# A change to a kernel

A Trainium2 kernel in raw Bass. Each change is traced through the code before it is run; then its result is given, and at the end why.

## The inputs

From the reference program:

~~~python
kernel_name = 'mk_vit_tower_cls_d1_tok_img1024_r4_167cc9'
~~~

The reference program's inputs, by name, type and shape:

~~~text
x: float32 [32, 3, 96, 96]
cls_tok: float32 [1, 1, 256]
L0_tok_W: float32 [768, 256]
L0_tok_b: float32 [256]
L0_tok_cls_token: float32 [1, 1, 256]
L0_tok_pos_emb: float32 [37, 256]
L0_attn_qkv_w: float32 [768, 256]
L0_attn_qkv_b: float32 [768]
L0_attn_o_w: float32 [256, 256]
L0_attn_o_b: float32 [256]
L0_attn_q_norm_w: float32 [16]
L0_attn_q_norm_b: float32 [16]
L0_attn_k_norm_w: float32 [16]
L0_attn_k_norm_b: float32 [16]
L0_ffn_w_gate: int32 [768, 256]
L0_ffn_w_up: int32 [768, 256]
L0_ffn_w_down: int32 [256, 768]
~~~

## The kernel

This version passes the check below. Parts that the changes do not touch are left out, as marked.

~~~python
from contextlib import ExitStack
import concourse.bass as bass
from concourse import mybir
from concourse.alu_op_type import AluOpType as ALU
ACT = mybir.ActivationFunctionType
F32 = mybir.dt.float32
F16 = mybir.dt.float16
I32 = mybir.dt.int32
AX = mybir.AxisListType
P = 128
BANK = 512
IMAGES, CH, SIDE, PATCH = 32, 3, 96, 16
GRID = SIDE // PATCH
EMB = 256
KE = EMB // P
TOK = GRID * GRID + 2
FEAT = CH * PATCH * PATCH
KF = FEAT // P
HALF = PATCH // 2
GI = 3
GT = GI * TOK
NG = -(-IMAGES // GI)
LAST_ROWS = (IMAGES - GI * (NG - 1)) * TOK
XIMG = 16
XROWS = XIMG * GRID
XTILES = IMAGES // XIMG
HEADS, HD = 16, 16
QKV = 3 * EMB
HG = 2
HR = P // HG // HD
PAIR = 2 * TOK
NPAIR = HEADS // 2
HID = 768
MT = HID // P
CG = 3
NCH = NG // CG
LN_EPS = 1e-5
RSQRT_MAGIC = float(0x5F3759DF)
NEWTON_TURNS = 3
NEWTON_OPS = 3 * NEWTON_TURNS + 1
QUANT = 1.0 / 127.0
XSCALE = 2.0 ** 11
HSCALE = 2.0 ** -3
class Group:
    def __init__(self, i, c):
        self.n = 2 * i + c
        self.buf = c % 2
        self.turn = i + c // 2
        self.real = not isinstance(self.n, int) or 0 <= self.n < NG
def positive(n):
    return not isinstance(n, int) or n > 0
def vit_kernel(nc, x, cls_tok, w_emb, b_emb, cls_token, pos_emb, qkv_w, qkv_b, o_w, o_b,
               qn_w, qn_b, kn_w, kn_b, w_gate, w_up, w_down, out):
    with ExitStack() as ctx:
        def sb(name, shape, dt=F32):
            return ctx.enter_context(nc.sbuf_tensor(name, shape, dt))
        def sem(name):
            return ctx.enter_context(nc.semaphore(name))
        ident = sb("ident", [P, P])
        ident16 = sb("ident16", [P, P], F16)
        xrow = sb("xrow", [P, XTILES, CH, PATCH, GRID, PATCH])
        xcut = sb("xcut", [P, CH, 2, GRID, HALF * PATCH])
        xpt = sb("xpt", [P, KF, NG * GI, TOK])
        xs = sb("xs", [P, 2, KF, GT])
        wemb = sb("wemb", [P, CH, 2, EMB])
        wqkv_raw = sb("wqkv_raw", [P, QKV // P, EMB])
# ... lines 67 to 90 left out
        ve_qk = sb("ve_qk", [P, 2 * HEADS])
        rstd_qk = sb("rstd_qk", [P, 2, 2 * HEADS])
        newton = sb("newton", [P, 2 * HEADS])
# ... lines 94 to 103 left out
        h2 = sb("h2", [P, NG, EMB])
# ... lines 105 to 110 left out
        x2hi = sb("x2hi", [P, KE, NG * GT], F16)
        x2lo = sb("x2lo", [P, KE, NG * GT], F16)
        wraw = xrow.rearrange("p t c a w b -> p t (c a w b)")[:, 0].bitcast(I32).rearrange("p (n e) -> p n e", n=3)
        w16 = sb("w16", [P, 3, MT * EMB], F16)
        wgt = sb("wgt", [P, KE, HID], F16)
        wut = sb("wut", [P, KE, HID], F16)
        wdt = sb("wdt", [P, MT, EMB], F16)
        sil = sb("sil", [P, 2, CG * GT])
        hf = sb("hf", [P, 2, CG * GT])
        hhi = sb("hhi", [P, 2, CG * GT], F16)
        hlo = sb("hlo", [P, 2, CG * GT], F16)
        def bank(name):
            return ctx.enter_context(nc.psum_tensor(name, [P, BANK], F32))
        score_ps = ctx.enter_context(nc.psum_tensor("score_ps", [P, HG, BANK], F32))
        spare_ps = ctx.enter_context(nc.psum_tensor("spare_ps", [P, 2, BANK], F32))
        ptq_ps0, ptq_ps1, out_ps, emb_ps = bank("ptq_ps0"), bank("ptq_ps1"), bank("out_ps"), bank("emb_ps")
        x_banks = [score_ps[:, 0], score_ps[:, 1], spare_ps[:, 0], spare_ps[:, 1]]
        x_loaded = [sem(f"x_loaded{t}") for t in range(XTILES)]
        wemb_loaded, wqkv_loaded, wo_loaded = sem("wemb_loaded"), sem("wqkv_loaded"), sem("wo_loaded")
# ... lines 130 to 138 left out
        xs_loaded = [sem(f"xs_loaded{b}") for b in range(2)]
# ... lines 140 to 147 left out
        newton_done = sem("newton_done")
        ve_qk_done, rstd_qk_done, qkn_done, qkt_evac = sem("ve_qk_done"), sem("rstd_qk_done"), sem("qkn_done"), sem("qkt_evac")
        max_done, sub_done, exp_done, sum_done = sem("max_done"), sem("sub_done"), sem("exp_done"), sem("sum_done")
        rsum_done, probs_ready, pt_evac, ot_evac = sem("rsum_done"), sem("probs_ready"), sem("pt_evac"), sem("ot_evac")
        h2_kept = sem("h2_kept")
        h2_ready, stats2_done, mv2_done, ve2_done = sem("h2_ready"), sem("stats2_done"), sem("mv2_done"), sem("ve2_done")
        rstd2_done, xn2_done, x2hi_done, x2lo_done = sem("rstd2_done"), sem("xn2_done"), sem("x2hi_done"), sem("x2lo_done")
        w16_ready, fwt_done, fwt_evac = sem("w16_ready"), sem("fwt_done"), sem("fwt_evac")
        gu_done, silu_done, hf_done = sem("gu_done"), sem("silu_done"), sem("hf_done")
        hhi_done, hlo_done, down_done = sem("hhi_done"), sem("hlo_done"), sem("down_done")
        y_ready, y_stored = sem("y_ready"), sem("y_stored")
        out_rows = out.rearrange("b t e -> (b t) e")
        FW_SETS = MT * KE
        FW_BATCH = 4
        QKT_EVACS = 1 + HR
        XT_WP = 3
        XT_BATCHES = KF * (GRID // XT_WP)
        W_BATCHES = (QKV // P) * KE // 4 + KE * KE // 4
        AHEAD, BEHIND = 2, 2
        steady = (NG - AHEAD - BEHIND) // 2
        def x_bank(n):
            return x_banks[n % 4] if n < XT_BATCHES else x_banks[2 + n % 2]
        def slots(eng, run_slot, before_slot):
            for s in range(-AHEAD, BEHIND):
                before_slot.get(s, lambda: None)()
                run_slot(0, s)
            with eng.Fori(0, steady) as i:
                run_slot(i, BEHIND)
                run_slot(i, BEHIND + 1)
            for s in range(BEHIND + 2 * steady, NG + BEHIND):
                run_slot(0, s)
        def x_turned(n):
            return x_bank(n)[:, 0:XT_WP * XROWS].rearrange("p (wp b hp) -> p wp b hp", wp=XT_WP, b=XIMG)
# ... lines 181 to 186 left out
        def _(sp):
            x_dram = x.rearrange("b c (hp p1) w -> b hp c (p1 w)", p1=PATCH)
            xrow_flat = xrow.rearrange("p t c a w b -> p t c (a w b)")
            def load_x(t):
                for c in range(CH):
                    sp.dma_start(xrow_flat[0:XROWS, t, c], x_dram[t * XIMG:(t + 1) * XIMG, :, c]).then_inc(x_loaded[t], 16)
            load_x(0)
            sp.dma_start(wqkv_raw[:], qkv_w.rearrange("(t p) k -> p t k", p=P)).then_inc(wqkv_loaded, 16)
            sp.dma_start(wo_raw[:], o_w.rearrange("(t p) k -> p t k", p=P)).then_inc(wo_loaded, 16)
            w_dram = w_emb.rearrange("(h p c) e -> p h (c e)", h=2, p=P)
            for hh in range(2):
                sp.dma_start(wemb[:, :, hh, :], w_dram[:, hh].rearrange("p (c e) -> p c e", c=CH)).then_inc(wemb_loaded, 16)
            for n, v in enumerate((qn_w, qn_b, kn_w, kn_b)):
                sp.dma_start(lnp[:, n:n + 1], v.partition_broadcast(P // HD).rearrange("r (d a) -> r d a", a=1)).then_inc(cols_loaded, 16)
            load_x(1)
            sp.wait_ge(xcut_ready, KF)
            for n, w in enumerate((w_gate, w_up)):
                sp.dma_start(wraw[:, n].rearrange("p (t k) -> p t k", t=MT), w.rearrange("(t p) k -> p t k", p=P)).then_inc(ffn_loaded[n], 16)
            sp.dma_start(wraw[:, 2].rearrange("p (t k) -> p t k", t=KE), w_down.rearrange("(t p) k -> p t k", p=P)).then_inc(ffn_loaded[2], 16)
            def move_v(g):
                if not g.real:
                    return
                count = g.n + 1
                sp.wait_ge(v_ready, count)
                sp.wait_ge(v2_free, count)
                for im in range(GI):
                    for hp in range(2):
                        sp.dma_start(v2[hp * TOK:(hp + 1) * TOK, g.buf, im, hp * HD:(hp + 1) * HD], vt[im * TOK:(im + 1) * TOK, g.buf, hp]).then_inc(v_moved[g.buf], 16)
            def slot(i, s):
                move_v(Group(i, s + 1))
            slots(sp, slot, {})
            for g in range(NG):
                sp.wait_ge(y_ready, g + 1)
                rows = GT if g < NG - 1 else LAST_ROWS
                sp.dma_start(out_rows[g * GT:g * GT + rows], h2[0:rows, g]).then_inc(y_stored, 16)
            sp.wait_ge(y_stored, 16 * NG)
        @block.gpsimd
        def _(pool):
            nc.gpsimd.memset(ident[:], 0.0).then_inc(ident_zero, 1)
            pool.wait_ge(ident_zero, 1)
            nc.gpsimd.affine_select(out=ident[:], in_=ident[:], compare_op=ALU.not_equal, fill=1.0, base=0,
                                    pattern=[[-1, P]], channel_multiplier=1).then_inc(ident_ready, 1)
            nc.gpsimd.memset(tok_pos[:], 0.0).then_inc(rows_zeroed, 1)
            nc.gpsimd.memset(xpt.rearrange("p k b t -> p k b t")[:, :, IMAGES:NG * GI, :], 0.0)
            nc.gpsimd.memset(xpt[:, :, 0:IMAGES, 0:2], 0.0).then_inc(xpt_zeroed, 1)
            nc.gpsimd.memset(mhalf[:], -0.5).then_inc(consts_ready, 1)
            nc.gpsimd.memset(qm[:], 0.0).then_inc(qm_zeroed, 1)
            for b in range(2):
                nc.gpsimd.memset(v2[:, b], 0.0).then_inc(v2_free, 1)
            pool.wait_ge(rows_zeroed, 1)
            for im in range(GI):
                r = im * TOK
                pool.dma_start(tok_pos[r + 1:r + TOK], pos_emb).then_inc(rows_loaded, 16)
                pool.dma_start(tok_add[r:r + 1], cls_tok.rearrange("a b e -> (a b) e")).then_inc(rows_loaded, 16)
                pool.dma_start(tok_add[r + 1:r + 2], cls_token.rearrange("a b e -> (a b) e")).then_inc(rows_loaded, 16)
                pool.dma_start(tok_add[r + 2:r + TOK], b_emb.partition_broadcast(TOK - 2)).then_inc(rows_loaded, 16)
            pool.dma_start(bqkv[0:GT], qkv_b.partition_broadcast(GT)).then_inc(rows_loaded, 16)
            pool.dma_start(bo[0:GT], o_b.partition_broadcast(GT)).then_inc(rows_loaded, 16)
            def residual(g):
                if not g.real:
                    return
                pool.wait_ge(h_ready, g.n + 1)
                nc.gpsimd.tensor_tensor(h2[0:GT, g.n], h_emb[0:GT, g.buf], bo[0:GT], ALU.add).then_inc(res_ready, 1)
            def rstd_of_tokens(g):
                if not g.real:
                    return
                pool.wait_ge(ve1_done, g.n + 1)
                nc.gpsimd.tensor_tensor(rstd1[0:GT, g.buf:g.buf + 1], ve1[0:GT, g.buf:g.buf + 1],
                                        mhalf[0:GT], ALU.pow).then_inc(rstd1_done, 1)
            def rstd_of_residual(g):
                if not g.real:
                    return
                pool.wait_ge(ve2_done, g.n + 1)
                nc.gpsimd.tensor_tensor(rstd2[0:GT], ve2[0:GT], mhalf[0:GT], ALU.pow).then_inc(rstd2_done, 1)
            def keep_residual(g):
                if not g.real:
                    return
                pool.wait_ge(h2_ready, g.n + 1)
                nc.gpsimd.tensor_copy(h2[0:GT, g.n], hcur[0:GT]).then_inc(h2_kept, 1)
            def norm_qk(g):
                if not g.real:
                    return
                pool.wait_ge(rstd_qk_done, g.n + 1)
                view = qk[0:GT, g.buf].rearrange("p (h d) -> p h d", d=HD)
                nc.gpsimd.tensor_tensor(view, view, rstd_qk[0:GT, g.buf].unsqueeze(2).to_broadcast([GT, 2 * HEADS, HD]),
                                        ALU.mult).then_inc(qkn_done, 1)
            def norm_probs(g):
                if not g.real:
                    return
                pool.wait_ge(rsum_done, g.n + 1)
                view = prob[0:GT, g.buf].rearrange("p j h k -> p (j h) k")
                nc.gpsimd.tensor_tensor(view, view, rsum[0:GT, g.buf].unsqueeze(2).to_broadcast([GT, HEADS, TOK]),
                                        ALU.mult).then_inc(probs_ready, 1)
            pool.wait_ge(rows_loaded, 16 * (4 * GI + 2))
            def slot(i, s):
                rstd_of_tokens(Group(i, s + 2))
                residual(Group(i, s + 2))
                norm_qk(Group(i, s + 1))
                norm_probs(Group(i, s))
                rstd_of_residual(Group(i, s - 1))
                keep_residual(Group(i, s - 1))
            def cast_ffn_weights():
                for w in range(3):
                    pool.wait_ge(ffn_loaded[w], 16)
                    nc.gpsimd.tensor_copy(w16[:, w], wraw[:, w]).then_inc(w16_ready, 1)
            slots(pool, slot, {1: cast_ffn_weights})
        @block.tensor
        def _(pe):
# ... lines 295 to 333 left out
            def turn_xn1(g):
                if not g.real:
                    return
                pe.wait_ge(xn1_done, g.n + 1)
                for k in range(KE):
                    mm = pe.transpose(emb_ps[:, k * GT:(k + 1) * GT], xn1[0:GT, g.buf, k * P:(k + 1) * P], ident[0:GT, 0:GT])
                mm.then_inc(x1t_done, 1)
# ... lines 341 to 402 left out
            def project_out(g):
                if not g.real:
                    return
                pe.wait_ge(ot_evac, g.n + 1)
                for k in range(KE):
                    mm = pe.matmul(out_ps[0:GT, 0:EMB], ot[:, k], wo[:, k], start=(k == 0), stop=(k == KE - 1))
                mm.then_inc(o_done, 1)
            def turn_xn2(g):
                if not g.real:
                    return
                pe.wait_ge(xn2_done, g.n + 1)
                for k in range(KE):
                    mm = pe.transpose(out_ps[:, k * GT:(k + 1) * GT], xn2[0:GT, k * P:(k + 1) * P], ident[0:GT, 0:GT])
                mm.then_inc(x2t_done, 1)
            def slot(i, s):
                embed(Group(i, s + 2))
                turn_probs(Group(i, s - 1))
                turn_xn2(Group(i, s - 2))
                scores(Group(i, s))
                turn_xn1(Group(i, s + 2))
                attend(Group(i, s - 1))
                turn_qk(Group(i, s + 1))
                project_qkv(Group(i, s + 2))
                project_out(Group(i, s - 1))
            def turn_ffn_weights():
                pe.wait_ge(ident16_ready, 1)
                pe.wait_ge(w16_ready, 3)
                for b in range(3 * FW_SETS // FW_BATCH):
# ... lines 431 to 433 left out
                    if b >= 2:
                        pe.wait_ge(fwt_evac, b - 1)
                    for q in range(FW_BATCH):
                        w, n = divmod(b * FW_BATCH + q, FW_SETS)
                        src = w16[:, w, n * P:(n + 1) * P]
                        mm = pe.transpose(spare_ps[:, b % 2].bitcast(F16)[:, q * P:(q + 1) * P], src, ident16[:])
                    mm.then_inc(fwt_done, 1)
            slots(pe, slot, {0: lambda: turn_x(1), 1: turn_ffn_weights})
            pe.wait_ge(sub_done, NG)
            pe.wait_ge(fwt_evac, 3 * FW_SETS // FW_BATCH)
            pe.wait_ge(x2lo_done, NG)
            pe.wait_ge(pt_evac, 2 * NG)
            acc = (ptq_ps0, ptq_ps1, out_ps)
            def gate_up(c, m, groups):
                T = groups * GT
                n = c * MT + m
                if positive(n - 1):
                    pe.wait_ge(hf_done, n - 1)
                for gate_or_up, w in ((score_ps, wgt), (spare_ps, wut)):
                    step = 0
                    for k in range(KE):
                        for part in (x2hi, x2lo):
                            mm = pe.matmul(gate_or_up[:, m % 2, 0:T], w[:, k, m * P:(m + 1) * P], part[:, k, bass.ds(c * (CG * GT), T)],
                                           start=(step == 0), stop=(step == 2 * KE - 1))
                            step += 1
                mm.then_inc(gu_done, 1)
            def down(c, m, groups):
                pe.wait_ge(hhi_done, c * MT + m + 1)
                pe.wait_ge(hlo_done, c * MT + m + 1)
                if m == 0 and positive(c):
                    pe.wait_ge(y_ready, c * CG)
                for q in range(groups):
                    for part in (hhi, hlo):
                        mm = pe.matmul(acc[q][0:GT, 0:EMB], part[:, m % 2, q * GT:(q + 1) * GT], wdt[:, m],
                                       start=(m == 0 and part is hhi), stop=(m == MT - 1 and part is hlo))
                mm.then_inc(down_done, 1)
            def chunk(c, groups):
                for m in range(MT):
                    gate_up(c, m, groups)
                    if m >= 1:
                        down(c, m - 1, groups)
                down(c, MT - 1, groups)
            chunk(0, CG)
            with pe.Fori(1, NCH) as c:
                chunk(c, CG)
            chunk(NCH, NG - NCH * CG)
        @block.scalar
        def _(act):
            def evac_x(t):
                for n in range(t * XT_BATCHES, (t + 1) * XT_BATCHES, 2):
                    act.wait_ge(xt_done, n + 1)
                    nc.scalar.copy(x_patches(n), x_turned(n)).then_inc(xt_evac_act, 1)
            evac_x(0)
            for m in range(4):
                act.wait_ge(wt_done, m + 1)
                nc.scalar.copy(wqkv[:, m // 2, (m % 2) * 3 * P:(m % 2 + 1) * 3 * P], (ptq_ps0, ptq_ps1)[m % 2][:, 0:3 * P]).then_inc(wt_evac, 1)
            for m in range(4, 6):
                act.wait_ge(wt_done, m + 1)
# ... lines 492 to 497 left out
            def load_xs(g):
                if not g.real:
                    return
                if positive(g.n - 1):
                    act.wait_ge(emb_done, g.n - 1)
                act.dma_start(xs[:, g.buf], xpt.rearrange("p k b t -> p k (b t)")[:, :, bass.ds(g.n * GT, GT)]).then_inc(xs_loaded[g.buf], 16)
# ... lines 504 to 511 left out
            def exponentials(g):
                if not g.real:
                    return
                act.wait_ge(sub_done, g.n + 1)
                view = prob[0:GT, g.buf].rearrange("p j h k -> p (j h k)")
                nc.scalar.activation(view, view, ACT.Exp, scale=float(HD) ** -0.5).then_inc(exp_done, 1)
# ... lines 518 to 524 left out
            def evac_x1t(g):
                if not g.real:
                    return
                act.wait_ge(x1t_done, g.n + 1)
                nc.scalar.copy(x1t[:, g.buf], emb_ps[:, 0:KE * GT].rearrange("p (k t) -> p k t", k=KE)).then_inc(x1t_evac, 1)
# ... lines 530 to 541 left out
            def squares(g):
                if not g.real:
                    return
                act.wait_ge(qk_ready, g.n + 1)
                if positive(g.n):
                    act.wait_ge(ss_done, g.n)
                nc.scalar.activation(sq[0:GT], qk[0:GT, g.buf], ACT.Square).then_inc(sq_done, 1)
            def high_x2(g):
                if not g.real:
                    return
                act.wait_ge(x2t_done, g.n + 1)
                nc.scalar.copy(x2hi[:, :, bass.ds(g.n * GT, GT)], out_ps[:, 0:KE * GT].rearrange("p (k t) -> p k t", k=KE)).then_inc(x2hi_done, 1)
            def slot(i, s):
                evac_pt(Group(i, s - 1))
                high_x2(Group(i, s - 2))
                evac_x1t(Group(i, s + 2))
                exponentials(Group(i, s))
                evac_ot(Group(i, s - 1))
                evac_qkt(Group(i, s + 1))
                load_xs(Group(i, s + 3))
                squares(Group(i, s + 2))
            def evac_later_x():
                evac_x(1)
                act.wait_ge(xt_evac_act, XTILES * XT_BATCHES // 2)
                act.wait_ge(xt_evac_dve, XTILES * XT_BATCHES // 2)
            def evac_ffn_weights():
                for b in range(3 * FW_SETS // FW_BATCH):
                    act.wait_ge(fwt_done, b + 1)
                    w, n = divmod(b * FW_BATCH, FW_SETS)
                    src = spare_ps[:, b % 2].bitcast(F16)[:, 0:FW_BATCH * P]
                    if w < 2:
                        dst = (wgt, wut)[w].rearrange("p k (m c) -> p m k c", c=P)[:, n // KE:(n + FW_BATCH) // KE]
                        nc.scalar.copy(dst, src.rearrange("p (m k c) -> p m k c", k=KE, c=P)).then_inc(fwt_evac, 1)
                    else:
                        for q in range(FW_BATCH):
                            k, m = divmod(n + q, MT)
                            cp = nc.scalar.copy(wdt[:, m, k * P:(k + 1) * P], src[:, q * P:(q + 1) * P])
                        cp.then_inc(fwt_evac, 1)
            load_xs(Group(0, 0))
            slots(act, slot, {0: evac_later_x, 1: evac_ffn_weights})
            def chunk(c, groups):
                T = groups * GT
                for m in range(MT):
                    n = c * MT + m
                    act.wait_ge(gu_done, n + 1)
                    if positive(n - 1):
                        act.wait_ge(hf_done, n - 1)
                    nc.scalar.activation(sil[:, m % 2, 0:T], score_ps[:, m % 2, 0:T], ACT.Silu, scale=QUANT / XSCALE).then_inc(silu_done, 1)
                    act.wait_ge(hf_done, n + 1)
                    if positive(n - 1):
                        act.wait_ge(down_done, n - 1)
                    nc.scalar.copy(hhi[:, m % 2, 0:T], hf[:, m % 2, 0:T]).then_inc(hhi_done, 1)
            chunk(0, CG)
            with act.Fori(1, NCH) as c:
                chunk(c, CG)
            chunk(NCH, NG - NCH * CG)
        @block.vector
        def _(dve):
            dve.wait_ge(ident_ready, 1)
            nc.vector.tensor_copy(ident16[:], ident[:]).then_inc(ident16_ready, 1)
            for p in range(HR):
                cols = ident.rearrange("p (j q d) -> p j q d", q=HR, d=HD)[:, :, p]
                nc.vector.tensor_reduce(par[:, p:p + 1], cols, AX.XY, ALU.add).then_inc(par_ready, 1)
            def cut_and_evac_x(t):
                dve.wait_ge(x_loaded[t], 16 * CH)
# ... lines 607 to 659 left out
            def token_variance(g):
                if not g.real:
                    return
                nc.vector.bn_aggr(mv1[0:GT, g.buf], stats1[0:GT, g.buf]).then_inc(mv1_done, 1)
                dve.wait_ge(mv1_done, g.n + 1)
                nc.vector.tensor_scalar(ve1[0:GT, g.buf:g.buf + 1], mv1[0:GT, g.buf, 1:2], LN_EPS, None, ALU.add).then_inc(ve1_done, 1)
# ... lines 666 to 690 left out
            def residual_variance(g):
                if not g.real:
                    return
                nc.vector.bn_aggr(mv2[0:GT], stats2[0:GT]).then_inc(mv2_done, 1)
                dve.wait_ge(mv2_done, g.n + 1)
                nc.vector.tensor_scalar(ve2[0:GT], mv2[0:GT, 1:2], LN_EPS, XSCALE ** -2, ALU.add, ALU.mult).then_inc(ve2_done, 1)
            def norm_residual(g):
                if not g.real:
                    return
                dve.wait_ge(rstd2_done, g.n + 1)
                nc.vector.tensor_scalar(xn2[0:GT], hcur[0:GT], mv2[0:GT, 0:1], rstd2[0:GT], ALU.subtract, ALU.mult).then_inc(xn2_done, 1)
# ... lines 702 to 712 left out
            def sum_squares(g):
                if not g.real:
                    return
                dve.wait_ge(sq_done, g.n + 1)
                nc.vector.tensor_reduce(ss[0:GT, g.buf], sq[0:GT].rearrange("p (h d) -> p h d", d=HD), AX.X, ALU.add).then_inc(ss_done, 1)
            def variance_qk(g):
                if not g.real:
                    return
                dve.wait_ge(ss_done, g.n + 1)
                nc.vector.tensor_scalar(ve_qk[0:GT], ss[0:GT, g.buf], 1.0 / HD, LN_EPS, ALU.mult, ALU.add).then_inc(ve_qk_done, 1)
            def rstd_heads(g):
                if not g.real:
                    return
                y, half, v = rstd_qk[0:GT, g.buf], newton[0:GT], ve_qk[0:GT]
                base = g.n * NEWTON_OPS
                dve.wait_ge(ve_qk_done, g.n + 1)
                if positive(g.n - 1):
                    dve.wait_ge(qkn_done, g.n - 1)
                nc.vector.tensor_scalar(half.bitcast(I32), v.bitcast(I32), 1, None, ALU.arith_shift_right).then_inc(newton_done, 1)
                dve.wait_ge(newton_done, base + 1)
                nc.vector.tensor_scalar(y.bitcast(I32), half.bitcast(I32), -1.0, RSQRT_MAGIC, ALU.mult, ALU.add).then_inc(newton_done, 1)
                for t in range(NEWTON_TURNS):
                    dve.wait_ge(newton_done, base + 3 * t + 2)
                    nc.vector.scalar_tensor_tensor(out=half, in0=y, scalar=-0.5, in1=y, op0=ALU.mult, op1=ALU.mult).then_inc(newton_done, 1)
                    dve.wait_ge(newton_done, base + 3 * t + 3)
                    nc.vector.tensor_tensor(half, half, v, ALU.mult).then_inc(newton_done, 1)
                    dve.wait_ge(newton_done, base + 3 * t + 4)
                    nc.vector.scalar_tensor_tensor(out=y, in0=half, scalar=1.5, in1=y, op0=ALU.add, op1=ALU.mult)\
                        .then_inc(newton_done if t < NEWTON_TURNS - 1 else rstd_qk_done, 1)
            def low_x2(g):
                if not g.real:
                    return
                dve.wait_ge(x2hi_done, g.n + 1)
                nc.vector.tensor_tensor(x2lo[:, :, bass.ds(g.n * GT, GT)], out_ps[:, 0:KE * GT].rearrange("p (k t) -> p k t", k=KE),
                                        x2hi[:, :, bass.ds(g.n * GT, GT)], ALU.subtract).then_inc(x2lo_done, 1)
            def slot(i, s):
                embedded, attended = Group(i, s + 2), Group(i, s - 1)
                embed_tokens(embedded)
                if embedded.real:
                    dve.wait_ge(stats1_done, embedded.n + 1)
                low_x2(Group(i, s - 2))
                token_variance(embedded)
                rstd_heads(Group(i, s + 1))
                norm_tokens(embedded)
                shift_scores(Group(i, s))
                sum_probs(Group(i, s))
                bias_qkv(embedded)
                add_attention(attended)
                if attended.real:
                    dve.wait_ge(stats2_done, attended.n + 1)
                sum_squares(embedded)
                residual_variance(attended)
                variance_qk(embedded)
                norm_residual(attended)
            slots(dve, slot, {0: lambda: cut_and_evac_x(1)})
            dve.wait_ge(h2_kept, NG)
            acc = (ptq_ps0, ptq_ps1, out_ps)
            def chunk(c, groups):
                T = groups * GT
                for m in range(MT):
                    n = c * MT + m
                    dve.wait_ge(silu_done, n + 1)
                    if positive(n - 1):
                        dve.wait_ge(hhi_done, n - 1)
                    nc.vector.scalar_tensor_tensor(out=hf[:, m % 2, 0:T], in0=spare_ps[:, m % 2, 0:T], scalar=QUANT / XSCALE * HSCALE,
                                                   in1=sil[:, m % 2, 0:T], op0=ALU.mult, op1=ALU.mult).then_inc(hf_done, 1)
                    dve.wait_ge(hhi_done, n + 1)
                    nc.vector.tensor_tensor(hlo[:, m % 2, 0:T], hf[:, m % 2, 0:T], hhi[:, m % 2, 0:T], ALU.subtract).then_inc(hlo_done, 1)
                dve.wait_ge(down_done, (c + 1) * MT)
                for q in range(groups):
                    row = h2[0:GT, c * CG + q]
                    nc.vector.scalar_tensor_tensor(out=row, in0=acc[q][0:GT, 0:EMB], scalar=QUANT / HSCALE,
                                                   in1=row, op0=ALU.mult, op1=ALU.add).then_inc(y_ready, 1)
            chunk(0, CG)
            with dve.Fori(1, NCH) as c:
                chunk(c, CG)
            chunk(NCH, NG - NCH * CG)
_INS = ["x", "cls_tok", "L0_tok_W", "L0_tok_b", "L0_tok_cls_token", "L0_tok_pos_emb", "L0_attn_qkv_w", "L0_attn_qkv_b",
        "L0_attn_o_w", "L0_attn_o_b", "L0_attn_q_norm_w", "L0_attn_q_norm_b", "L0_attn_k_norm_w", "L0_attn_k_norm_b",
        "L0_ffn_w_gate", "L0_ffn_w_up", "L0_ffn_w_down"]
def kernel(**inputs):
# ... lines 794 to 798 left out
    for name in _INS:
        a = _np.ascontiguousarray(inputs[name])
        arrays[f"in_{name}"] = a
        args.append(nc.dram_tensor(f"in_{name}", a.shape, mybir.dt.from_np(a.dtype), kind="ExternalInput").ap())
    args.append(nc.dram_tensor("out_0", (IMAGES, TOK, EMB), F32, kind="ExternalOutput").ap())
# ... lines 804 to 807 left out
~~~

## The check

Each version is built for the chip and then run in the instruction-level simulator with its race detector on. The run must end, and the outputs must be finite and agree with the reference within bounds. A version can fail by a data race, a semaphore race, a deadlock, NaN or inf, wrong values, a read of memory that it has not written, or a refusal by the build. The simulator fills memory that was never written with NaN and refuses most reads of bytes that still belong to an earlier tile. The race detector takes semaphore waits and drains, with what follows from them, as order. Queue order serves between TensorE's matmuls and transposes, except in the row-tile case below; on another engine it does not order a compute instruction's write after an earlier compute instruction's read, whatever the distance. It also counts as data races, when nothing orders them, two engines on one PSUM bank and 32-partition quadrant, reads included; two matmuls from different row tiles of one tiling mode into one bank and quadrant; and two Pool instructions in which different Q7 cores both read or both write the same 16 partitions, the cores being counted from each operand's start partition. A wait on an engine's compute instruction covers its earlier compute instructions. Most reads of SBUF or PSUM bytes last written under another tensor's name are refused, padding included.

## Change 1, to the kernel above

~~~diff
--- before.py
+++ after.py
@@ -32,11 +32,12 @@
 NPAIR = HEADS // 2
 HID = 768
 MT = HID // P
-CG = 3
-NCH = NG // CG
+CG = 2
+NCH = -(-NG // CG)
 LN_EPS = 1e-5
 RSQRT_MAGIC = float(0x5F3759DF)
 NEWTON_TURNS = 3
+FFN_SLOT = 3
 NEWTON_OPS = 3 * NEWTON_TURNS + 1
 QUANT = 1.0 / 127.0
 XSCALE = 2.0 ** 11
@@ -47,6 +48,12 @@
         self.buf = c % 2
         self.turn = i + c // 2
         self.real = not isinstance(self.n, int) or 0 <= self.n < NG
+class Chunk:
+    def __init__(self, i, s):
+        self.n = i + (s - FFN_SLOT) // 2
+        known = isinstance(self.n, int)
+        self.real = not known or 0 <= self.n < NCH
+        self.groups = min(CG, NG - CG * self.n) if known else CG
 def positive(n):
     return not isinstance(n, int) or n > 0
 def vit_kernel(nc, x, cls_tok, w_emb, b_emb, cls_token, pos_emb, qkv_w, qkv_b, o_w, o_b,
@@ -60,7 +67,7 @@
         ident16 = sb("ident16", [P, P], F16)
         xrow = sb("xrow", [P, XTILES, CH, PATCH, GRID, PATCH])
         xcut = sb("xcut", [P, CH, 2, GRID, HALF * PATCH])
-        xpt = sb("xpt", [P, KF, NG * GI, TOK])
+        xpt = sb("xpt", [P, KF, (NG + 1) * GI, TOK])
         xs = sb("xs", [P, 2, KF, GT])
         wemb = sb("wemb", [P, CH, 2, EMB])
         wqkv_raw = sb("wqkv_raw", [P, QKV // P, EMB])
@@ -115,7 +122,8 @@
         wgt = sb("wgt", [P, KE, HID], F16)
         wut = sb("wut", [P, KE, HID], F16)
         wdt = sb("wdt", [P, MT, EMB], F16)
-        sil = sb("sil", [P, 2, CG * GT])
+        th = sb("th", [P, 2, CG * GT])
+        gated = sb("gated", [P, 2, CG * GT])
         hf = sb("hf", [P, 2, CG * GT])
         hhi = sb("hhi", [P, 2, CG * GT], F16)
         hlo = sb("hlo", [P, 2, CG * GT], F16)
@@ -123,6 +131,7 @@
             return ctx.enter_context(nc.psum_tensor(name, [P, BANK], F32))
         score_ps = ctx.enter_context(nc.psum_tensor("score_ps", [P, HG, BANK], F32))
         spare_ps = ctx.enter_context(nc.psum_tensor("spare_ps", [P, 2, BANK], F32))
+        gu_ps, acc_ps = spare_ps[:, 0], spare_ps[:, 1]
         ptq_ps0, ptq_ps1, out_ps, emb_ps = bank("ptq_ps0"), bank("ptq_ps1"), bank("out_ps"), bank("emb_ps")
         x_banks = [score_ps[:, 0], score_ps[:, 1], spare_ps[:, 0], spare_ps[:, 1]]
         x_loaded = [sem(f"x_loaded{t}") for t in range(XTILES)]
@@ -153,9 +162,9 @@
         h2_ready, stats2_done, mv2_done, ve2_done = sem("h2_ready"), sem("stats2_done"), sem("mv2_done"), sem("ve2_done")
         rstd2_done, xn2_done, x2hi_done, x2lo_done = sem("rstd2_done"), sem("xn2_done"), sem("x2hi_done"), sem("x2lo_done")
         w16_ready, fwt_done, fwt_evac = sem("w16_ready"), sem("fwt_done"), sem("fwt_evac")
-        gu_done, silu_done, hf_done = sem("gu_done"), sem("silu_done"), sem("hf_done")
+        gu_free, gu_done, tanh_done, gated_done = sem("gu_free"), sem("gu_done"), sem("tanh_done"), sem("gated_done")
         hhi_done, hlo_done, down_done = sem("hhi_done"), sem("hlo_done"), sem("down_done")
-        y_ready, y_stored = sem("y_ready"), sem("y_stored")
+        acc_free, y_stored = sem("acc_free"), sem("y_stored")
         out_rows = out.rearrange("b t e -> (b t) e")
         FW_SETS = MT * KE
         FW_BATCH = 4
@@ -164,17 +173,17 @@
         XT_BATCHES = KF * (GRID // XT_WP)
         W_BATCHES = (QKV // P) * KE // 4 + KE * KE // 4
         AHEAD, BEHIND = 2, 2
-        steady = (NG - AHEAD - BEHIND) // 2
+        steady = (NG - AHEAD - FFN_SLOT) // 2
         def x_bank(n):
             return x_banks[n % 4] if n < XT_BATCHES else x_banks[2 + n % 2]
         def slots(eng, run_slot, before_slot):
-            for s in range(-AHEAD, BEHIND):
+            for s in range(-AHEAD, FFN_SLOT):
                 before_slot.get(s, lambda: None)()
                 run_slot(0, s)
             with eng.Fori(0, steady) as i:
-                run_slot(i, BEHIND)
-                run_slot(i, BEHIND + 1)
-            for s in range(BEHIND + 2 * steady, NG + BEHIND):
+                run_slot(i, FFN_SLOT)
+                run_slot(i, FFN_SLOT + 1)
+            for s in range(FFN_SLOT + 2 * steady, FFN_SLOT + 2 * NCH):
                 run_slot(0, s)
         def x_turned(n):
             return x_bank(n)[:, 0:XT_WP * XROWS].rearrange("p (wp b hp) -> p wp b hp", wp=XT_WP, b=XIMG)
@@ -215,10 +224,11 @@
             def slot(i, s):
                 move_v(Group(i, s + 1))
             slots(sp, slot, {})
-            for g in range(NG):
-                sp.wait_ge(y_ready, g + 1)
-                rows = GT if g < NG - 1 else LAST_ROWS
-                sp.dma_start(out_rows[g * GT:g * GT + rows], h2[0:rows, g]).then_inc(y_stored, 16)
+            for c in range(NCH):
+                sp.wait_ge(acc_free, c + 2)
+                for g in range(c * CG, min((c + 1) * CG, NG)):
+                    rows = GT if g < NG - 1 else LAST_ROWS
+                    sp.dma_start(out_rows[g * GT:g * GT + rows], h2[0:rows, g]).then_inc(y_stored, 16)
             sp.wait_ge(y_stored, 16 * NG)
         @block.gpsimd
         def _(pool):
@@ -227,7 +237,7 @@
             nc.gpsimd.affine_select(out=ident[:], in_=ident[:], compare_op=ALU.not_equal, fill=1.0, base=0,
                                     pattern=[[-1, P]], channel_multiplier=1).then_inc(ident_ready, 1)
             nc.gpsimd.memset(tok_pos[:], 0.0).then_inc(rows_zeroed, 1)
-            nc.gpsimd.memset(xpt.rearrange("p k b t -> p k b t")[:, :, IMAGES:NG * GI, :], 0.0)
+            nc.gpsimd.memset(xpt[:, :, IMAGES:(NG + 1) * GI, :], 0.0)
             nc.gpsimd.memset(xpt[:, :, 0:IMAGES, 0:2], 0.0).then_inc(xpt_zeroed, 1)
             nc.gpsimd.memset(mhalf[:], -0.5).then_inc(consts_ready, 1)
             nc.gpsimd.memset(qm[:], 0.0).then_inc(qm_zeroed, 1)
@@ -278,12 +288,29 @@
                 nc.gpsimd.tensor_tensor(view, view, rsum[0:GT, g.buf].unsqueeze(2).to_broadcast([GT, HEADS, TOK]),
                                         ALU.mult).then_inc(probs_ready, 1)
             pool.wait_ge(rows_loaded, 16 * (4 * GI + 2))
+            def low_hidden(c, m):
+                if not c.real:
+                    return
+                n, T = c.n * MT + m, c.groups * GT
+                pool.wait_ge(hhi_done, n + 1)
+                nc.gpsimd.tensor_tensor(hlo[:, m % 2, 0:T], hf[:, m % 2, 0:T], hhi[:, m % 2, 0:T], ALU.subtract).then_inc(hlo_done, 1)
             def slot(i, s):
+                c, first = Chunk(i, s), s % 2 == 1
                 rstd_of_tokens(Group(i, s + 2))
                 residual(Group(i, s + 2))
                 norm_qk(Group(i, s + 1))
-                norm_probs(Group(i, s))
-                rstd_of_residual(Group(i, s - 1))
+                if first:
+                    low_hidden(c, 0)
+                    norm_probs(Group(i, s))
+                    low_hidden(c, 1)
+                    rstd_of_residual(Group(i, s - 1))
+                    low_hidden(c, 2)
+                else:
+                    low_hidden(c, 3)
+                    low_hidden(c, 4)
+                    norm_probs(Group(i, s))
+                    low_hidden(c, 5)
+                    rstd_of_residual(Group(i, s - 1))
                 keep_residual(Group(i, s - 1))
             def cast_ffn_weights():
                 for w in range(3):
@@ -414,16 +441,61 @@
                 for k in range(KE):
                     mm = pe.transpose(out_ps[:, k * GT:(k + 1) * GT], xn2[0:GT, k * P:(k + 1) * P], ident[0:GT, 0:GT])
                 mm.then_inc(x2t_done, 1)
+            def gate_up(c, m):
+                if not c.real:
+                    return
+                T = c.groups * GT
+                if m == 0:
+                    pe.wait_ge(x2lo_done, c.n * CG + c.groups)
+                pe.wait_ge(gu_free, c.n * MT + m + 1)
+                for u, w in enumerate((wgt, wut)):
+                    for k in range(KE):
+                        for part in (x2hi, x2lo):
+                            mm = pe.matmul(gu_ps[:, u * T:(u + 1) * T], w[:, k, m * P:(m + 1) * P], part[:, k, bass.ds(c.n * (CG * GT), T)],
+                                           start=(k == 0 and part is x2hi), stop=(k == KE - 1 and part is x2lo))
+                mm.then_inc(gu_done, 1)
+            def down(c, m):
+                if not c.real:
+                    return
+                pe.wait_ge(hhi_done, c.n * MT + m + 1)
+                pe.wait_ge(hlo_done, c.n * MT + m + 1)
+                if m == 0:
+                    pe.wait_ge(acc_free, c.n + 1)
+                for q in range(c.groups):
+                    for part in (hhi, hlo):
+                        mm = pe.matmul(acc_ps[0:GT, q * EMB:(q + 1) * EMB], part[:, m % 2, q * GT:(q + 1) * GT], wdt[:, m],
+                                       start=(m == 0 and q == 0 and part is hhi), stop=(m == MT - 1 and part is hlo), skip_group_check=True)
+                mm.then_inc(down_done, 1)
             def slot(i, s):
+                c, first = Chunk(i, s), s % 2 == 1
                 embed(Group(i, s + 2))
+                if not first:
+                    down(c, 1)
+                    down(c, 2)
+                    gate_up(c, 3)
                 turn_probs(Group(i, s - 1))
                 turn_xn2(Group(i, s - 2))
                 scores(Group(i, s))
+                if first:
+                    gate_up(c, 0)
+                else:
+                    down(c, 3)
+                    gate_up(c, 4)
                 turn_xn1(Group(i, s + 2))
                 attend(Group(i, s - 1))
+                if not first:
+                    gate_up(c, 5)
                 turn_qk(Group(i, s + 1))
                 project_qkv(Group(i, s + 2))
+                if first:
+                    gate_up(c, 1)
+                    down(c, 0)
+                else:
+                    down(c, 4)
+                    down(c, 5)
                 project_out(Group(i, s - 1))
+                if first:
+                    gate_up(c, 2)
             def turn_ffn_weights():
                 pe.wait_ge(ident16_ready, 1)
                 pe.wait_ge(w16_ready, 3)
@@ -439,44 +511,6 @@
                         mm = pe.transpose(spare_ps[:, b % 2].bitcast(F16)[:, q * P:(q + 1) * P], src, ident16[:])
                     mm.then_inc(fwt_done, 1)
             slots(pe, slot, {0: lambda: turn_x(1), 1: turn_ffn_weights})
-            pe.wait_ge(sub_done, NG)
-            pe.wait_ge(fwt_evac, 3 * FW_SETS // FW_BATCH)
-            pe.wait_ge(x2lo_done, NG)
-            pe.wait_ge(pt_evac, 2 * NG)
-            acc = (ptq_ps0, ptq_ps1, out_ps)
-            def gate_up(c, m, groups):
-                T = groups * GT
-                n = c * MT + m
-                if positive(n - 1):
-                    pe.wait_ge(hf_done, n - 1)
-                for gate_or_up, w in ((score_ps, wgt), (spare_ps, wut)):
-                    step = 0
-                    for k in range(KE):
-                        for part in (x2hi, x2lo):
-                            mm = pe.matmul(gate_or_up[:, m % 2, 0:T], w[:, k, m * P:(m + 1) * P], part[:, k, bass.ds(c * (CG * GT), T)],
-                                           start=(step == 0), stop=(step == 2 * KE - 1))
-                            step += 1
-                mm.then_inc(gu_done, 1)
-            def down(c, m, groups):
-                pe.wait_ge(hhi_done, c * MT + m + 1)
-                pe.wait_ge(hlo_done, c * MT + m + 1)
-                if m == 0 and positive(c):
-                    pe.wait_ge(y_ready, c * CG)
-                for q in range(groups):
-                    for part in (hhi, hlo):
-                        mm = pe.matmul(acc[q][0:GT, 0:EMB], part[:, m % 2, q * GT:(q + 1) * GT], wdt[:, m],
-                                       start=(m == 0 and part is hhi), stop=(m == MT - 1 and part is hlo))
-                mm.then_inc(down_done, 1)
-            def chunk(c, groups):
-                for m in range(MT):
-                    gate_up(c, m, groups)
-                    if m >= 1:
-                        down(c, m - 1, groups)
-                down(c, MT - 1, groups)
-            chunk(0, CG)
-            with pe.Fori(1, NCH) as c:
-                chunk(c, CG)
-            chunk(NCH, NG - NCH * CG)
         @block.scalar
         def _(act):
             def evac_x(t):
@@ -551,50 +585,65 @@
                     return
                 act.wait_ge(x2t_done, g.n + 1)
                 nc.scalar.copy(x2hi[:, :, bass.ds(g.n * GT, GT)], out_ps[:, 0:KE * GT].rearrange("p (k t) -> p k t", k=KE)).then_inc(x2hi_done, 1)
+            def tanh_gate(c, m):
+                if not c.real:
+                    return
+                T = c.groups * GT
+                act.wait_ge(gu_done, c.n * MT + m + 1)
+                nc.scalar.activation(th[:, m % 2, 0:T], gu_ps[:, 0:T], ACT.Tanh, scale=0.5 * QUANT / XSCALE).then_inc(tanh_done, 1)
+            def high_hidden(c, m):
+                if not c.real:
+                    return
+                T = c.groups * GT
+                act.wait_ge(gu_free, c.n * MT + m + 2)
+                nc.scalar.copy(hhi[:, m % 2, 0:T], hf[:, m % 2, 0:T]).then_inc(hhi_done, 1)
             def slot(i, s):
+                c, first = Chunk(i, s), s % 2 == 1
+                if not first:
+                    tanh_gate(c, 3)
                 evac_pt(Group(i, s - 1))
                 high_x2(Group(i, s - 2))
+                if not first:
+                    high_hidden(c, 3)
                 evac_x1t(Group(i, s + 2))
+                tanh_gate(c, 0 if first else 4)
                 exponentials(Group(i, s))
+                high_hidden(c, 0 if first else 4)
                 evac_ot(Group(i, s - 1))
+                if not first:
+                    tanh_gate(c, 5)
                 evac_qkt(Group(i, s + 1))
+                if not first:
+                    high_hidden(c, 5)
                 load_xs(Group(i, s + 3))
                 squares(Group(i, s + 2))
+                if first:
+                    tanh_gate(c, 1)
+                    high_hidden(c, 1)
+                    tanh_gate(c, 2)
+                    high_hidden(c, 2)
             def evac_later_x():
                 evac_x(1)
                 act.wait_ge(xt_evac_act, XTILES * XT_BATCHES // 2)
                 act.wait_ge(xt_evac_dve, XTILES * XT_BATCHES // 2)
             def evac_ffn_weights():
-                for b in range(3 * FW_SETS // FW_BATCH):
+                batches = 3 * FW_SETS // FW_BATCH
+                for b in range(batches):
+                    done = {batches - 2: acc_free, batches - 1: gu_free}.get(b, fwt_evac)
                     act.wait_ge(fwt_done, b + 1)
                     w, n = divmod(b * FW_BATCH, FW_SETS)
                     src = spare_ps[:, b % 2].bitcast(F16)[:, 0:FW_BATCH * P]
                     if w < 2:
                         dst = (wgt, wut)[w].rearrange("p k (m c) -> p m k c", c=P)[:, n // KE:(n + FW_BATCH) // KE]
-                        nc.scalar.copy(dst, src.rearrange("p (m k c) -> p m k c", k=KE, c=P)).then_inc(fwt_evac, 1)
+                        nc.scalar.copy(dst, src.rearrange("p (m k c) -> p m k c", k=KE, c=P)).then_inc(done, 1)
                     else:
                         for q in range(FW_BATCH):
                             k, m = divmod(n + q, MT)
                             cp = nc.scalar.copy(wdt[:, m, k * P:(k + 1) * P], src[:, q * P:(q + 1) * P])
-                        cp.then_inc(fwt_evac, 1)
+                        cp.then_inc(done, 1)
             load_xs(Group(0, 0))
             slots(act, slot, {0: evac_later_x, 1: evac_ffn_weights})
-            def chunk(c, groups):
-                T = groups * GT
-                for m in range(MT):
-                    n = c * MT + m
-                    act.wait_ge(gu_done, n + 1)
-                    if positive(n - 1):
-                        act.wait_ge(hf_done, n - 1)
-                    nc.scalar.activation(sil[:, m % 2, 0:T], score_ps[:, m % 2, 0:T], ACT.Silu, scale=QUANT / XSCALE).then_inc(silu_done, 1)
-                    act.wait_ge(hf_done, n + 1)
-                    if positive(n - 1):
-                        act.wait_ge(down_done, n - 1)
-                    nc.scalar.copy(hhi[:, m % 2, 0:T], hf[:, m % 2, 0:T]).then_inc(hhi_done, 1)
-            chunk(0, CG)
-            with act.Fori(1, NCH) as c:
-                chunk(c, CG)
-            chunk(NCH, NG - NCH * CG)
+            act.wait_ge(xs_loaded[NG % 2], 16 * (NG // 2 + 1))
         @block.vector
         def _(dve):
             dve.wait_ge(ident_ready, 1)
@@ -720,73 +769,89 @@
                     return
                 dve.wait_ge(ss_done, g.n + 1)
                 nc.vector.tensor_scalar(ve_qk[0:GT], ss[0:GT, g.buf], 1.0 / HD, LN_EPS, ALU.mult, ALU.add).then_inc(ve_qk_done, 1)
-            def rstd_heads(g):
-                if not g.real:
-                    return
-                y, half, v = rstd_qk[0:GT, g.buf], newton[0:GT], ve_qk[0:GT]
-                base = g.n * NEWTON_OPS
+            def guess_rstd(g):
+                if not g.real:
+                    return
+                y, half = rstd_qk[0:GT, g.buf], newton[0:GT]
                 dve.wait_ge(ve_qk_done, g.n + 1)
                 if positive(g.n - 1):
                     dve.wait_ge(qkn_done, g.n - 1)
-                nc.vector.tensor_scalar(half.bitcast(I32), v.bitcast(I32), 1, None, ALU.arith_shift_right).then_inc(newton_done, 1)
-                dve.wait_ge(newton_done, base + 1)
+                nc.vector.tensor_scalar(half.bitcast(I32), ve_qk[0:GT].bitcast(I32), 1, None, ALU.arith_shift_right).then_inc(newton_done, 1)
+                dve.wait_ge(newton_done, g.n * NEWTON_OPS + 1)
                 nc.vector.tensor_scalar(y.bitcast(I32), half.bitcast(I32), -1.0, RSQRT_MAGIC, ALU.mult, ALU.add).then_inc(newton_done, 1)
-                for t in range(NEWTON_TURNS):
-                    dve.wait_ge(newton_done, base + 3 * t + 2)
-                    nc.vector.scalar_tensor_tensor(out=half, in0=y, scalar=-0.5, in1=y, op0=ALU.mult, op1=ALU.mult).then_inc(newton_done, 1)
-                    dve.wait_ge(newton_done, base + 3 * t + 3)
-                    nc.vector.tensor_tensor(half, half, v, ALU.mult).then_inc(newton_done, 1)
-                    dve.wait_ge(newton_done, base + 3 * t + 4)
-                    nc.vector.scalar_tensor_tensor(out=y, in0=half, scalar=1.5, in1=y, op0=ALU.add, op1=ALU.mult)\
-                        .then_inc(newton_done if t < NEWTON_TURNS - 1 else rstd_qk_done, 1)
+            def newton_turn(g, t):
+                if not g.real:
+                    return
+                y, half = rstd_qk[0:GT, g.buf], newton[0:GT]
+                count = g.n * NEWTON_OPS + 3 * t + 2
+                dve.wait_ge(newton_done, count)
+                nc.vector.scalar_tensor_tensor(out=half, in0=y, scalar=-0.5, in1=y, op0=ALU.mult, op1=ALU.mult).then_inc(newton_done, 1)
+                dve.wait_ge(newton_done, count + 1)
+                nc.vector.tensor_tensor(half, half, ve_qk[0:GT], ALU.mult).then_inc(newton_done, 1)
+                dve.wait_ge(newton_done, count + 2)
+                nc.vector.scalar_tensor_tensor(out=y, in0=half, scalar=1.5, in1=y, op0=ALU.add, op1=ALU.mult)\
+                    .then_inc(newton_done if t < NEWTON_TURNS - 1 else rstd_qk_done, 1)
             def low_x2(g):
                 if not g.real:
                     return
                 dve.wait_ge(x2hi_done, g.n + 1)
                 nc.vector.tensor_tensor(x2lo[:, :, bass.ds(g.n * GT, GT)], out_ps[:, 0:KE * GT].rearrange("p (k t) -> p k t", k=KE),
                                         x2hi[:, :, bass.ds(g.n * GT, GT)], ALU.subtract).then_inc(x2lo_done, 1)
+            def hidden(c, m):
+                if not c.real:
+                    return
+                n, T = c.n * MT + m, c.groups * GT
+                dve.wait_ge(tanh_done, n + 1)
+                nc.vector.scalar_tensor_tensor(out=gated[:, m % 2, 0:T], in0=th[:, m % 2, 0:T], scalar=1.0, in1=gu_ps[:, 0:T],
+                                               op0=ALU.add, op1=ALU.mult).then_inc(gated_done, 1)
+                dve.wait_ge(gated_done, n + 1)
+                nc.vector.scalar_tensor_tensor(out=hf[:, m % 2, 0:T], in0=gu_ps[:, T:2 * T], scalar=0.5 * (QUANT / XSCALE) ** 2 * HSCALE,
+                                               in1=gated[:, m % 2, 0:T], op0=ALU.mult, op1=ALU.mult).then_inc(gu_free, 1)
+            def add_ffn(c):
+                if not c.real:
+                    return
+                dve.wait_ge(down_done, (c.n + 1) * MT)
+                dve.wait_ge(h2_kept, c.n * CG + c.groups)
+                for q in range(c.groups):
+                    row = h2[0:GT, c.n * CG + q]
+                    y = nc.vector.scalar_tensor_tensor(out=row, in0=acc_ps[0:GT, q * EMB:(q + 1) * EMB], scalar=QUANT / HSCALE,
+                                                       in1=row, op0=ALU.mult, op1=ALU.add)
+                y.then_inc(acc_free, 1)
             def slot(i, s):
                 embedded, attended = Group(i, s + 2), Group(i, s - 1)
+                c, first = Chunk(i, s), s % 2 == 1
                 embed_tokens(embedded)
                 if embedded.real:
                     dve.wait_ge(stats1_done, embedded.n + 1)
                 low_x2(Group(i, s - 2))
                 token_variance(embedded)
-                rstd_heads(Group(i, s + 1))
+                newton_turn(Group(i, s + 1), 1)
                 norm_tokens(embedded)
+                if not first:
+                    hidden(c, 3)
+                newton_turn(Group(i, s + 1), 2)
                 shift_scores(Group(i, s))
+                hidden(c, 0 if first else 4)
                 sum_probs(Group(i, s))
+                if not first:
+                    hidden(c, 5)
                 bias_qkv(embedded)
+                if first:
+                    hidden(c, 1)
                 add_attention(attended)
                 if attended.real:
                     dve.wait_ge(stats2_done, attended.n + 1)
                 sum_squares(embedded)
                 residual_variance(attended)
                 variance_qk(embedded)
+                guess_rstd(embedded)
+                newton_turn(embedded, 0)
                 norm_residual(attended)
+                if first:
+                    hidden(c, 2)
+                else:
+                    add_ffn(c)
             slots(dve, slot, {0: lambda: cut_and_evac_x(1)})
-            dve.wait_ge(h2_kept, NG)
-            acc = (ptq_ps0, ptq_ps1, out_ps)
-            def chunk(c, groups):
-                T = groups * GT
-                for m in range(MT):
-                    n = c * MT + m
-                    dve.wait_ge(silu_done, n + 1)
-                    if positive(n - 1):
-                        dve.wait_ge(hhi_done, n - 1)
-                    nc.vector.scalar_tensor_tensor(out=hf[:, m % 2, 0:T], in0=spare_ps[:, m % 2, 0:T], scalar=QUANT / XSCALE * HSCALE,
-                                                   in1=sil[:, m % 2, 0:T], op0=ALU.mult, op1=ALU.mult).then_inc(hf_done, 1)
-                    dve.wait_ge(hhi_done, n + 1)
-                    nc.vector.tensor_tensor(hlo[:, m % 2, 0:T], hf[:, m % 2, 0:T], hhi[:, m % 2, 0:T], ALU.subtract).then_inc(hlo_done, 1)
-                dve.wait_ge(down_done, (c + 1) * MT)
-                for q in range(groups):
-                    row = h2[0:GT, c * CG + q]
-                    nc.vector.scalar_tensor_tensor(out=row, in0=acc[q][0:GT, 0:EMB], scalar=QUANT / HSCALE,
-                                                   in1=row, op0=ALU.mult, op1=ALU.add).then_inc(y_ready, 1)
-            chunk(0, CG)
-            with dve.Fori(1, NCH) as c:
-                chunk(c, CG)
-            chunk(NCH, NG - NCH * CG)
 _INS = ["x", "cls_tok", "L0_tok_W", "L0_tok_b", "L0_tok_cls_token", "L0_tok_pos_emb", "L0_attn_qkv_w", "L0_attn_qkv_b",
         "L0_attn_o_w", "L0_attn_o_b", "L0_attn_q_norm_w", "L0_attn_q_norm_b", "L0_attn_k_norm_w", "L0_attn_k_norm_b",
         "L0_ffn_w_gate", "L0_ffn_w_up", "L0_ffn_w_down"]
~~~

### Trace

1. Hunks in order.
- Constants: CG=2, NCH=6, FFN_SLOT=3 (NG=11, GT=114, MT=6).
- `Chunk`: n = i+(s-3)//2; `groups` is CG inside the loop.
- `xpt` grows to 36 images.
- `th`, `gated` replace `sil`.
- `gu_ps`, `acc_ps` are banks 0 and 1 of `spare_ps`.
- Semaphores `gu_free`, `tanh_done`, `gated_done`, `acc_free` appear; `hf_done`, `silu_done`, `y_ready` go.
- `slots`: prologue -2..2, steady=3, tail 9..14.
- SP stores wait on `acc_free`.
- Pool: wider memset, `low_hidden` writes `hlo`.
- PE: `gate_up`, `down` move into slots; the tail and its four waits go.
- ACT: `tanh_gate`, `high_hidden`; weight batches 7 and 8 raise `acc_free`, `gu_free`; final `xs_loaded` wait.
- DVE: Newton split over slots, `hidden`, `add_ffn`.

2. Does the loop stay in range? Slots 3..8 run in `Fori`, i=0..2. `load_xs(Group(i, s+3))` reaches n=4+4+3=11 at i=2, s=4, counted real because n is symbolic. It reads columns 1254..1368 of `xpt`, which now holds 36×38=1368, and images 32..35 are covered by the memset. Its wait `emb_done >= 10` is raised in slot 7. Buffer 1 receives n=1,3,..,11, six DMAs, 96, matching `16 * (NG // 2 + 1)`. All other groups in the loop reach at most n=10. Chunk c runs in slots 3+2c and 4+2c; chunk 5 has one group. In range.

3. Operands and space. `gu_ps` uses 2T=456 columns and `acc_ps` 512, each within a bank. Both `hidden` instructions and `add_ffn` take one PSUM input. `low_hidden` touches SBUF only, all operands starting at partition 0. SBUF: `xpt` adds 6×3×38×4=2736 bytes; the hidden buffers go from 8208 to 7296 bytes, net 1824 more. The total cannot be formed from the printed lines. Tanh shares a set with exp, per the Trainium skill, "ScalarE: Activation LUTs".

4. Values. With g the scaled gate, `(th + 1) * gu` times `0.5 * (QUANT / XSCALE) ** 2 * HSCALE` times up equals g·sigmoid(g)·up·HSCALE, as before. In `down`, only the first matmul of a chunk has `start`; group q=1 uses columns 256..512 of the same bank, finds its bits cleared and overwrites. The Trainium skill, "PSUM — Partial Sum Buffer", gives this idiom for disjoint columns.

5. Counts. There are 9 weight batches; batch 7 uses bank 1 and raises `acc_free` to 1, batch 8 uses bank 0 and raises `gu_free` to 1. The printed PE wait `fwt_evac >= b - 1` peaks at 7, and batches 0..6 supply 7. Lines 431 to 433 are left out. `gate_up` n waits `gu_free >= n+1`, met by `hidden` n-1; `high_hidden` n waits n+2, met by `hidden` n. SP waits `acc_free >= c+2`, met by `add_ffn(c)`. ACT's batch 8 wait covers the `wgt`, `wut`, `wdt` copies before it.

6. Bank `gu_ps`. PE writes after `gu_free`, ACT reads after `gu_done`, DVE reads after `tanh_done`, and `gu_free` follows DVE's second read. The three engines never share the bank unordered. `acc_ps`: `add_ffn` waits `down_done`, the next chunk's m=0 waits `acc_free`.

7. Is `hf` overwritten before n-2 is read? `hidden` n has no wait on `hhi_done` or `hlo_done`, so order must come through `tanh_done` n. PE order per chunk: g0, g1, d0, g2, d1, d2, g3, d3, g4, g5, d4, d5. `down` n-2 waits on both `hhi_done` and `hlo_done` and precedes `gate_up` n in every case: d0<g2, d1<g3, d2<g4, d3<g5, d4<next g0, d5<next g1. The chain down → gate_up → tanh → hidden closes it. The same chain, continued through `gu_free` and `hhi_done`, orders the `hhi` and `hlo` rewrites after the matmul reads of n-2, since `gu_done` covers earlier matmuls. `th` and `gated` n-2 are covered by the `gu_free` wait of `gate_up` n.

8. Newton split. Group g does guess and turn 0 in slot g-2, turns 1 and 2 in slot g-1, before group g+1's guess. Increments per group: 2+3+3+2=10=NEWTON_OPS. Is `ve_qk` rewritten under a read? `variance_qk` of g+1 follows turn 2's `wait_ge(newton_done, count + 2)`, which covers the read. Is `newton` rewritten under turn 2's last read of `half`? `guess_rstd` waits `ve_qk_done`, raised by a later DVE instruction, which covers it. `qkn_done >= g.n - 1` comes from Pool's slot g-3.

9. Deadlock in an odd slot (s=3). g0 needs `x2lo_done >= 2`: `low_x2` of group 1 at the head of DVE's slot, fed by `turn_xn2` and `high_x2`, both earlier. Then tanh0 → exp needs `shift_scores`, which precedes hidden0; Pool's low0 precedes `norm_probs`. g1 follows `project_qkv`; tanh1 follows `squares`, which needs `bias_qkv`, placed before hidden1. d0 → `project_out` → `add_attention` follows hidden1. g2 needs hidden1. high1 → low1 → `rstd_of_residual` needs `residual_variance`; `sum_squares` needs `squares`, before tanh1. hidden2 → high2 → low2 → `keep_residual`. No cycle.

10. Even slot (s=4). d1, d2 need low1, low2 from the previous slot; these do not depend on `embed`. g3 → tanh3 → `evac_pt`, `high_x2` → DVE `low_x2`, `norm_tokens`, hidden3. `norm_tokens` needs `rstd_of_tokens`, first on Pool. ACT high3 precedes `evac_x1t`; Pool low3 follows `norm_qk`, which needs turn 2, placed after hidden3 with only DVE waits. d3 → g4 → `turn_xn1` → `evac_x1t` → tanh4 → exp → hidden4 → high4 → low4 → `norm_probs` needs `sum_probs`, after hidden4. `attend` → g5 → `evac_ot` → tanh5 → `evac_qkt` needs `turn_qk`, after g5. hidden5 precedes `bias_qkv`, and tanh5 does not need it. d4 needs low4, before `norm_probs`; d5 needs low5, after `norm_probs`. `project_out` → `add_attention` → `add_ffn`, which needs `h2_kept >= 2`, raised in slot 2. No cycle. The waits inside `embed`, `scores`, `attend`, `project_qkv`, `evac_pt`, `evac_ot` and `evac_qkt` are left out.

11. Removed waits. `sub_done`, `pt_evac` guarded `score_ps` and `ptq_ps`, no longer used by the FFN; `fwt_evac`, `x2lo_done`, `h2_kept` have counterparts in steps 5, 9, 10. At the end, chunk 5 needs `x2lo_done >= 11` (slot 12) and runs in slot 13. The extra load into `xs[:, 1]` waits `emb_done >= 10`, covering group 9's read. Its increment takes `xs_loaded[1]` from 80 to 96; the wait at 80 belongs to `embed` of group 9, already ordered before it.

12. Weighing. No printed line leads to a failure. The riskiest new access is the write of `hf[:, m % 2]` in `hidden`, closed by `pe.wait_ge(hlo_done, c.n * MT + m + 1)` in `down` n-2 ahead of `gate_up` n. What remains lies in unprinted waits and the unformed SBUF total. The version is expected to pass.

Verdict before the run: it passes the check (chance of passing: 66 in 100).

### Result

The version passed the check.

## Why change 1 passed

A near version failed with a semaphore race:

~~~text
SemaphoreRace: The program ends on core 0 but no engine of the core is ordered after these semaphore increments. Wait for each on core 0 before the program ends (a plain Pool drain also waits for Pool's own DMAs):
  semaphore $130 xs_loaded1: Activation (I-1848) (incremented it to 96)
~~~

From that version to this one:

~~~diff
--- before.py
+++ after.py
@@ -644,4 +644,5 @@
             load_xs(Group(0, 0))
             slots(act, slot, {0: evac_later_x, 1: evac_ffn_weights})
+            act.wait_ge(xs_loaded[NG % 2], 16 * (NG // 2 + 1))
         @block.vector
         def _(dve):
~~~

The weak place is the loop's upper end. `steady = (NG - AHEAD - FFN_SLOT) // 2` is 3, so `Fori` runs slots 3 to 8, and at i=2, s=4 `load_xs(Group(i, s + 3))` has n = 2·2+7 = 11. Inside the loop `n` is symbolic, so `Group.real` is true and a twelfth DMA is issued for a group that does not exist. In the kernel before the change the loop ran slots 2 to 7 and n stopped at 10, so every load had a consumer.

Two lines keep the read legal: `xpt` grown to `(NG + 1) * GI` images (columns 1254 to 1368) and the wider memset. A third line orders an engine after the DMA's increment: `act.wait_ge(xs_loaded[NG % 2], 16 * (NG // 2 + 1))`. Buffer 1 takes n = 1, 3, 5, 7, 9, 11, six DMAs, 96. In slot 9 `embed`, whose body is left out, gets group 11 with `real` false; the near version's message confirms that no consumer waits for the last 16.

The near version lacks that wait, and its message names exactly this: `xs_loaded1`, raised to 96 by Activation (I-1848). The rule comes from the message: a DMA's increment needs an engine ordered after it before the program ends. On the chip: not run.

The trace in hindsight. The forecast was right. Step 2 decided it: it found the load at n=11 and matched six DMAs, 96, to the final wait, though step 12 named the `hf` write as the riskiest access and not this DMA. In step 2, "n=4+4+3=11 at i=2, s=4" and "All other groups in the loop reach at most n=10" both hold on recount. Step 11's "the wait at 80 belongs to `embed` of group 9" rested on left-out lines, as did steps 5, 9 and 10 in part. The result settles the SBUF total, the build's acceptance, and the absence of a cycle through the unprinted waits in the simulator.

To carry over. When the bounds of a `Fori` move and its existence guard is true for any symbolic index, recount the largest index each prefetch reaches. A DMA issued for a group with no consumer needs written source bytes and an engine ordered after its increment before the program ends, here by a wait on the final semaphore value.
